# A change to a kernel

A Trainium2 kernel in raw Bass. Each change is traced through the code before it is run; then its result is given, and at the end why.

## The inputs

From the reference program:

~~~python
kernel_name = 'mk_vit_tower_d2_tok_img512_r4_921aa7'
~~~

The reference program's inputs, by name, type and shape:

~~~text
x: float32 [64, 3, 224, 224]
L0_tok_W: float32 [128, 2352]
L0_tok_b: float32 [128]
L0_tok_class_token: float32 [1, 128]
L0_tok_pos_embed: float32 [65, 128]
L0_attn_W_in: float32 [256, 128]
L0_attn_b_in: float32 [256]
L0_attn_W_out: float32 [128, 128]
L0_attn_b_out: float32 [128]
L0_attn_A: float32 [128]
L0_attn_B: float32 [128]
L0_attn_gamma: float32 [128]
L0_attn_beta: float32 [128]
L0_ffn_router_w: float32 [8, 128]
L0_ffn_router_b: float32 [8]
L0_ffn_fc1_w: float32 [8, 512, 128]
L0_ffn_fc1_b: float32 [8, 512]
L0_ffn_fc2_w: float32 [8, 128, 256]
L0_ffn_fc2_b: float32 [8, 128]
L1_attn_W_Q: float32 [128, 128]
L1_attn_b_Q: float32 [128]
L1_attn_W_K: float32 [128, 128]
L1_attn_b_K: float32 [128]
L1_attn_W_V: float32 [128, 128]
L1_attn_b_V: float32 [128]
L1_attn_W_O: float32 [128, 128]
L1_attn_b_O: float32 [128]
L1_ffn_ln1_g: float32 [128]
L1_ffn_ln1_b: float32 [128]
L1_ffn_Wq: float32 [128, 128]
L1_ffn_bq: float32 [128]
L1_ffn_Wk: float32 [128, 128]
L1_ffn_bk: float32 [128]
L1_ffn_Wv: float32 [128, 128]
L1_ffn_bv: float32 [128]
L1_ffn_Wo: float32 [128, 128]
L1_ffn_bo: float32 [128]
L1_ffn_gate_W: float32 [128, 8]
L1_ffn_gate_b: float32 [8]
L1_ffn_W1: float32 [8, 128, 512]
L1_ffn_b1: float32 [8, 512]
L1_ffn_W2: float32 [8, 512, 128]
L1_ffn_b2: float32 [8, 128]
~~~

## The kernel

This version passes the check below. Parts that the changes do not touch are left out, as marked.

~~~python
from contextlib import ExitStack
import concourse.bass as bass
from concourse import mybir
F32 = mybir.dt.float32
I32 = mybir.dt.int32
BF16 = mybir.dt.bfloat16
ALU = mybir.AluOpType
ACT = mybir.ActivationFunctionType
AX = mybir.AxisListType
D = 128
B = 64
S = 65
NP = S - 1
GI = 8
G = B // GI
GT = GI * S
TP = 104
# ... lines 18 to 21 left out
H = 8
DK = D // H
HA = DK + 1
E = 8
TOP = (2, 1)
ET = 128
NE = tuple(-(-((k * B * S + E * (ET - 1)) // ET) // 8) * 8 for k in TOP)
UNITS = (2, 4)
RING = 8
HALF = GI // 2 * S
# ... lines 32 to 35 left out
C_TOKB, C_CLS, C_BZ, C_BG, C_B, C_A = range(6)
C_ATT = 6
C_HEAD = 12
NCOL = C_HEAD + H
R_BOUT, R_GAMMA, R_BETA, R_BO0, R_BO1, R_G1, R_B1 = range(7)
NROW = 7
M_Z, M_G, M_OUT, M_ATT = 0, 1, 2, 3
NMAT = 11
# ... lines 44 to 47 left out
def build_program(nc, d):
    ctx = ExitStack()
    with ctx:
# ... lines 51 to 54 left out
        ps = ctx.enter_context(nc.psum_tensor("ps", [128, 8, 512], F32))
        h_tok = sb("h_tok", [TP, NT, D])
        xf_all = sb("xf_all", [TP, NT, D])
        mats = sb("mats", [D, NMAT, D])
        cols = sb("cols", [D, NCOL])
        rows = sb("rows", [TP, NROW, D])
        route_w = sb("route_w", [D, 2, E])
        route_b = sb("route_b", [TP, 2, E])
        bias2 = sb("bias2", [128, E, D])
        down_w = sb("down_w", [128, E, 4, D])
        ident = sb("ident", [128, 128])
# ... lines 66 to 76 left out
        maskf = sb("maskf", [S, HALF])
        maskb = sb("maskb", [S, HALF], BF16)
        ids = sb("ids", [TP, E])
        logits = sb("logits", [TP, NT, E])
# ... lines 81 to 94 left out
        keysM, at = carve(at, D, (2, GI, H, S))
        qT, at = carve(at, D, (2, GT))
        vals, at = carve(at, S, (2, GI, H, HA))
        outT, at = carve(at, D, (2, GT))
        keysT, at = carve(at, D, (GT,))
        diff, at = carve(at, S, (2, H, S))
        prob, at = carve(at, S, (2, H, S))
        probT, at = carve(at, S, (2, H, S))
# ... lines 103 to 114 left out
        for _ in range(9):
            r, at = carve(at, TP, (NT, E))
# ... lines 117 to 122 left out
        for _ in range(5):
            r, at = carve(at, TP, (E,))
            re.append(r)
        et = []
        for _ in range(3):
            r, at = carve(at, TP, (E, NT))
            et.append(r)
        counted_i = sb("counted_i", [TP, 2, E], I32)
        past, at = carve(at, 1, (max(NE), E))
# ... lines 132 to 134 left out
        xT = sb("xT", [D, GT])
# ... lines 136 to 146 left out
        tT = sb("tT", [D, GT])
        peak = sb("peak", [S, 2, H])
        rden = sb("rden", [S, H])
# ... lines 150 to 174 left out
        def load(dst, src):
            loads.append((dst, src))
        load(wp[:, 0:KF, :], d["wp"])
        load(wp[0:KR, KF, :], d["wpr"])
        load(cols[:, :], d["cols"])
        load(posT[:, :], d["posT"])
        load(mats[:, :, :], d["mats"])
# ... lines 182 to 188 left out
        names = ("patch_mm patch_read tok_turned h_saved norm_ready norm_turned normT_ready zg_mm gate_ready "
                 "bz_ready carry_ready state_ready out_mm xb_ready hb_ready out_read y_ready scaled_ready h_ready "
                 "xf_ready xf_turned xfT_ready xfT_kept logit_mm logit_ready stats_ready mean_ready "
                 "spread_ready rstd_ready shrink_step").split()
# ... lines 193 to 197 left out
        def norm_stats(dve, q, src, count):
            stats, mv = q["tiles"][0:2]
            for t in range(T):
                last = dve.bn_stats(stats[:, t, :], src[:, t, :])
# ... lines 202 to 216 left out
        def norm_apply(dve, q, dst, src, count, r=None):
# ... lines 218 to 222 left out
            for t in range(T):
                last = dve.tensor_scalar(dst[:, t, :], src[:, t, :], mv[:, t, 0:1], rstd[:, t:t + 1],
# ... lines 225 to 255 left out
        def p1_tensor(pe):
            q = p1
            def turn_tokens(g):
                pe.wait_ge(q["patch_read"], g + 1)
                after(pe, q["out_read"], g)
                for t in range(T):
                    last = pe.transpose(tok_tile(2, t), tokT[:, :, :].rearrange("p a s -> p (a s)")[:, t * TP:(t + 1) * TP],
                                        ident[:, :])
                last.then_inc(q["tok_turned"], 1)
            def turn_norm(g):
                pe.wait_ge(q["norm_ready"], g + 1)
                after(pe, q["xfT_kept"], g)
                for t in range(T):
                    last = pe.transpose(feat_tile(4, t), xn[:, 0, t, :], ident[0:TP, 0:TP])
                last.then_inc(q["norm_turned"], 1)
            def project(g):
                pe.wait_ge(q["normT_ready"], g + 1)
                pe.wait_ge(q["h_saved"], g + 1)
                for m, bank in ((M_Z, 2), (M_G, 4)):
                    for k, (o, n) in enumerate(SPLIT):
                        last = pe.matmul(ps[:, bank + k, 0:n], mats[:, m, :], xT[:, o:o + n], start=True, stop=True)
                last.then_inc(q["zg_mm"], 1)
            def project_out(g):
                pe.wait_ge(q["state_ready"], GI * g + GI)
                for t in range(T):
                    last = pe.matmul(tok_tile(2, t), state[:, :, :].rearrange("p a s -> p (a s)")[:, t * TP:(t + 1) * TP],
                                     mats[:, M_OUT, :], start=True, stop=True)
                last.then_inc(q["out_mm"], 1)
            def turn_router(g):
                pe.wait_ge(q["xf_ready"], g + 1)
                pe.wait_ge(q["gate_ready"], g + 1)
                for t in range(T):
                    last = pe.transpose(feat_tile(4, t), xf[:, t, :], ident[0:TP, 0:TP])
                last.then_inc(q["xf_turned"], 1)
            def router(g):
                pe.wait_ge(q["xfT_ready"], g + 1)
                after(pe, q["logit_ready"], g)
                for t in range(T):
                    last = pe.matmul(ps[0:TP, 6, t * E:(t + 1) * E], tT[:, t * TP:(t + 1) * TP], route_w[:, 0, :],
# ... lines 295 to 342 left out
        def p1_scalar(act):
            q = p1
            def emit(i, par):
                if has(i, 1, G + 1):
                    g = i - 1
                    act.wait_ge(q["tok_turned"], g + 1)
                    act.activation(h_tok[:, bass.ts(g, T), :], tok_psum(2), ACT.Copy).then_inc(q["h_saved"], 1)
                if has(i, 2, G + 2):
# ... lines 351 to 353 left out
                    for k, (o, n) in enumerate(SPLIT):
                        last = act.activation(tT[:, o:o + n], ps[:, 4 + k, 0:n], ACT.Copy)
                    last.then_inc(q["xfT_ready"], 1)
                    last = act.activation(xf_all[:, bass.ts(g, T), :], xf[:, :, :], ACT.Copy)
                    last.then_inc(q["xfT_kept"], 1)
                if has(i, 1, G + 1):
# ... lines 360 to 362 left out
                    for k, (o, n) in enumerate(SPLIT):
                        last = act.activation(xT[:, o:o + n], ps[:, 4 + k, 0:n], ACT.Copy)
# ... lines 365 to 367 left out
                    for k, (o, n) in enumerate(SPLIT):
                        last = act.activation(gate[:, o:o + n], ps[:, 4 + k, 0:n], ACT.Sigmoid,
                                              bias=cols[:, C_BG:C_BG + 1])
# ... lines 371 to 397 left out
        def p1_vector(dve):
            q = p1
            def emit(i, par):
# ... lines 401 to 408 left out
                if has(i, 2, G + 2):
                    g = i - 2
                    dve.wait_ge(q["logit_mm"], g + 1)
                    dve.tensor_tensor(logits[:, bass.ts(g, T), :],
                                      ps[0:TP, 6, 0:T * E].rearrange("p (t e) -> p t e", e=E),
                                      route_b[:, 0:1, :].broadcast_to([TP, T, E]), ALU.add)\
                       .then_inc(q["logit_ready"], 1)
                if has(i, 1, G + 1):
                    g = i - 1
                    dve.wait_ge(q["zg_mm"], g + 1)
                    for k, (o, n) in enumerate(SPLIT):
                        dve.tensor_scalar(bz[:, o:o + n], ps[:, 2 + k, 0:n], cols[:, C_BZ:C_BZ + 1],
                                          cols[:, C_B:C_B + 1], ALU.add, ALU.mult)
                    dve.wait_ge(q["gate_ready"], g + 1)
                    dve.tensor_scalar(ga[:, :], gate[:, :], cols[:, C_A:C_A + 1], None, ALU.mult)\
# ... lines 424 to 426 left out
                    for b in range(GI):
                        prev = state[:, (b - 1) % GI, :]
                        if b:
                            dve.wait_ge(q["state_ready"], GI * g + b)
                        dve.tensor_tensor(carried[:, :], ga[:, b * S:(b + 1) * S], prev, ALU.mult)\
# ... lines 432 to 444 left out
                    norm_apply(dve, q, xf, y, 3 * g + 2, r=kept).then_inc(q["y_ready"], 1)
                    dve.wait_ge(q["y_ready"], g + 1)
# ... lines 447 to 456 left out
                if has(i, 0, G):
# ... lines 458 to 460 left out
                    dve.scalar_tensor_tensor(out=tokT[:, :, 1:S],
                                             in0=ps[:, par, :].rearrange("p (a s) -> p a s", s=NP),
                                             scalar=cols[:, C_TOKB:C_TOKB + 1],
# ... lines 464 to 468 left out
            dve.tensor_tensor(tokT[:, 0, 0:1], cols[:, C_CLS:C_CLS + 1], posT[:, 0:1], ALU.mult).then_inc(s_const, 1)
# ... lines 470 to 491 left out
        def route_vector(dve, layer):
# ... lines 493 to 498 left out
            def wide(v):
                return v[:, :].unsqueeze(2).broadcast_to([TP, NT, E])
            idw = ids[:, :].unsqueeze(1).broadcast_to([TP, NT, E])
# ... lines 502 to 527 left out
            then(dve.tensor_copy(et[0], ps[0:TP, 1, 0:NT * E].rearrange("p (t e) -> p e t", e=E)))
            for e in range(E):
# ... lines 530 to 535 left out
            then(dve.tensor_tensor_scan(re[1], ones[:, 0:E], re[0], 0.0, ALU.mult, ALU.add))
# ... lines 537 to 539 left out
            then(dve.tensor_tensor(et[0], et[2], re[3].unsqueeze(2).broadcast_to([TP, E, NT]), ALU.add))
            then(dve.tensor_tensor(rt[6], ps[0:TP, 0, 0:NT * E].rearrange("p (t e) -> p t e", e=E),
# ... lines 542 to 547 left out
            then(dve.tensor_tensor(past[:, 0:N, :], re[1][0:1, :].unsqueeze(1).broadcast_to([1, N, E]),
                                   tile_no[:, 0:N].unsqueeze(2).broadcast_to([1, N, E]), ALU.is_le))
            then(dve.tensor_reduce(past_n[:, 0:N], past[:, 0:N, :], AX.X, ALU.add))
            dve.tensor_scalar(tile_expert[:, 0:N], past_n[:, 0:N], float(E - 1), None, ALU.min)\
               .then_inc(q["slots_ready"], 1)
        def route_tensor(pe, layer):
# ... lines 554 to 556 left out
            pe.matmul(ps[0:TP, 0, 0:NT * E], later[:, :], chosen, start=True, stop=True)
            pe.matmul(ps[0:TP, 1, 0:NT * E], ones[:, :], chosen, start=True, stop=True).then_inc(q["counted"], 1)
# ... lines 559 to 595 left out
        def expert_of(eng, t):
            return eng.value_load(tile_expert[0:1, bass.ds(t, 1)], min_val=0, max_val=E - 1)
# ... lines 598 to 621 left out
        def experts_tensor(pe, layer):
# ... lines 623 to 625 left out
            def turn_rows(t, r):
                pe.wait_ge(tile_in[r], ring_count(t, r, base, 32))
                after(pe, q["rowsT_ready"], t + (base - 1))
                pe.transpose(ps[:, 6 + r % 2, 0:ET], rows_in[:, r, :], ident[:, :]).then_inc(q["rows_turned"], 1)
# ... lines 630 to 651 left out
                    down(t, r, e)
            tiles(pe, emit, layer, -2)
        def experts_scalar(act, layer):
            q = ex
            base = NE[0] * layer
            act.activation(warm[:, :], ident[0:1, 0:1], ACT.Silu if layer == 0 else ACT.Gelu_apprx_tanh)
            def emit(t, r):
                if layer == 0 and within(t + 2, layer):
                    n, p = t + 2, r % 2
                    act.wait_ge(q["rows_turned"], n + (base + 1))
                    act.activation(rowsT[:, p, :], ps[:, 6 + p, 0:ET], ACT.Copy).then_inc(q["rowsT_ready"], 1)
                if within(t + 1, layer):
                    n, r1 = t + 1, (r + 1) % RING
                    act.wait_ge(q["up_mm"], n + (base + 1))
                    if layer == 0:
                        for c in range(2):
                            last = act.activation(silu_h[:, r1 % 2, c * ET:(c + 1) * ET],
                                                  ps[:, r1 % 2, c * ET:(c + 1) * ET], ACT.Silu,
                                                  bias=up_w[:, r1, 4 * D + c:4 * D + c + 1])
                        last.then_inc(q["silu_ready"], 1)
                    else:
                        for c in range(4):
                            last = act.activation(hid[:, r1 % 2, c, :], ps[:, r1 % 2, c * ET:(c + 1) * ET],
                                                  ACT.Gelu_apprx_tanh, bias=up_w[:, r1, 4 * D + c:4 * D + c + 1])
                        last.then_inc(q["hid_ready"], 1)
            tiles(act, emit, layer, -2)
        def experts_vector(dve, layer):
            q = ex
            base = NE[0] * layer
            def emit(t, r):
                e = expert_of(dve, t) if within(t, layer) else None
                if layer == 1 and within(t + 2, layer):
                    n, p = t + 2, r % 2
                    dve.wait_ge(q["rows_turned"], n + (base + 1))
                    dve.tensor_copy(rowsT[:, p, :], ps[:, 6 + p, 0:ET]).then_inc(q["rowsT_ready"], 1)
                if layer == 0 and within(t + 1, layer):
                    n, r1 = t + 1, (r + 1) % RING
                    dve.wait_ge(q["silu_ready"], n + 1)
                    for c in range(2):
                        last = dve.scalar_tensor_tensor(
                            out=hid[:, r1 % 2, c, :], in0=ps[:, 2 + r1 % 2, c * ET:(c + 1) * ET],
                            scalar=up_w[:, r1, 4 * D + 2 + c:4 * D + 3 + c],
                            in1=silu_h[:, r1 % 2, c * ET:(c + 1) * ET], op0=ALU.add, op1=ALU.mult)
                    last.then_inc(q["hid_ready"], 1)
                if within(t, layer):
                    dve.wait_ge(q["down_mm"], t + (base + 1))
                    if not isinstance(t, int) or t + base >= RING:
                        dve.wait_ge(tile_out[r], ring_count(t, r, base - RING, 16))
                    dve.tensor_tensor(rows_out[:, r, :], ps[:, 4 + r % 2, 0:D],
                                      bias2[:, bass.ds(e, 1), :].squeeze(1), ALU.add).then_inc(q["out_ready"], 1)
            tiles(dve, emit, layer, -2)
        def all_results(pool, layer):
            for r in range(RING):
                pool.wait_ge(tile_out[r], 16 * sum(NE[:layer + 1]) // RING)
        def gather(pool, layer, dst, index, signal):
            pool.indirect_dma_start(out=dst, out_offset=None, in_=d[f"results{layer}"],
                                    in_offset=bass.IndirectOffsetOnAxis(ap=index, axis=0)).then_inc(signal, 16)
        def last_gpsimd(pool):
            all_results(pool, 1)
            for g in range(G):
                for t in range(g * T, (g + 1) * T):
                    gather(pool, 1, got_all[:, t, :], slot[:, 0, t:t + 1], got_in[g])
        def last_count(g):
            return 16 * T * (1 + (2 * G // 2 if g < 2 else 0))
        def last_vector(dve):
            for g in range(G):
                dve.wait_ge(got_in[g], last_count(g))
                for t in range(g * T, (g + 1) * T):
                    last = dve.scalar_tensor_tensor(out=h_tok[:, t, :], in0=got_all[:, t, :],
                                                    scalar=weight[:, 0, t:t + 1], in1=h_tok[:, t, :],
                                                    op0=ALU.mult, op1=ALU.add)
                last.then_inc(s_last, 1)
        def last_sync(sp):
            for g in range(G):
                sp.wait_ge(s_last, g + 1)
                sp.dma_start(d["out"][:, g * T:(g + 1) * T, :], h_tok[:, g * T:(g + 1) * T, :]).then_inc(s_out, 16)
            sp.wait_ge(s_out, 16 * G)
        JOBS = ("f0", "f1", "t0", "t1", "k0", "k1", "q0", "q1", "v0", "v1", "g0", "g1", "g2")
        JOB_SLOT = {"f0": 2, "f1": 2, "t0": 3, "t1": 3, "k0": 4, "k1": 4, "q0": 5, "q1": 5, "v0": 6, "v1": 6,
                    "g0": 7, "g1": 7, "g2": 7}
# ... lines 732 to 738 stand in the diff
        fin = {n: sem("fin_" + n) for n in ("stats_ready", "mean_ready", "spread_ready", "rstd_ready")}
        fin["tiles"] = norm_tiles[1]
        def job_group(i, j):
# ... lines 742 to 758 stand in the diff
            n = GI * i + (m + r)
            return (not isinstance(i, int) or 0 <= n < B), n
# ... lines 761 to 766 stand in the diff
            M = M_ATT + 4 * layer
            def take(i, j):
                before = job_before(i, j, layer)
                if before:
                    pe.wait_ge(q["empty"][before[0]], before[1] + (1 + (L if before[0][0] != "g" else 0)))
            def job(i, j, par):
                g = job_group(i, j)
                gp = 1 - par
                take(i, j)
                h = int(j[1])
                half = slice(h * HALF, (h + 1) * HALF)
                tiles = range(4) if h == 0 else range(4, 5)
                if j[0] == "f":
# ... lines 780 to 803 stand in the diff
                for m in range(GI):
                    ok, n = img(i, m, 1)
                    if ok:
                        p, b = (m + 1) % 2, (m + 1) % GI
                        gp = par if m + 1 < GI else 1 - par
                        g = i if m + 1 < GI else i + 1
                        if b in (0, GI // 2):
                            pe.wait_ge(q["keysM_ready"], 2 * g + (2 * L + (1 if b == 0 else 2)))
                            pe.wait_ge(q["empty"]["q1"], g + (L + 1))
                        after(pe, q["diff_ready"], n + (N0 - 1))
                        for k in range(2):
                            bank = ps[0:S, 2 * p + k, 0:HALF]
                            if layer == 0:
                                pe.matmul(bank, identb[0:S, 0:S], maskb[:, :], start=True, stop=False)
                            last = pe.matmul(bank, qT[:, gp, b * S:(b + 1) * S],
                                             keysM[:, gp, b, 4 * k:4 * k + 4, :].rearrange("p h s -> p (h s)"),
                                             start=(layer == 1), stop=True)
                        last.then_inc(q["scores_mm"], 1)
                    ok, n = img(i, m, -2)
                    if ok:
                        pe.wait_ge(q["o_ready"], n + (N0 + 1))
                        pe.transpose(ps[:, 6, 256:256 + S], o_tok[:, m % 2, :], ident[0:S, 0:S]).then_inc(q["o_turned"], 1)
# ... lines 826 to 835 stand in the diff
                        p, b = (m - 1) % 2, (m - 1) % GI
# ... lines 837 to 842 stand in the diff
                        last.then_inc(q["av_mm"], 1)
                    for j in job_list(i, layer):
                        if JOB_SLOT[j] == m:
                            job(i, j, par)
            steps(pe, emit, AT_FIRST, AT_INNER, AT_LAST)
        def attention_scalar(act, layer):
            q = at_
            L, N0 = G * layer, B * layer
            C = C_ATT + 3 * layer
            def job(i, j, par):
                g = job_group(i, j)
                gp = 1 - par
                h = int(j[1])
                half = slice(h * HALF, (h + 1) * HALF)
                tok = slice(0, 4 * TP) if h == 0 else slice(4 * TP, GT)
# ... lines 858 to 874 stand in the diff
            def emit(i, par):
                for m in range(GI):
                    ok, n = img(i, m, -2)
                    if ok:
# ... lines 879 to 893 stand in the diff
                        act.wait_ge(q["diff_ready"], n + (N0 + 1))
                        act.activation(prob[:, p, :, :], diff[:, p, :, :], ACT.Exp, scale=DK ** -0.5)\
                           .then_inc(q["prob_ready"], 1)
                    for j in job_list(i, layer):
                        if JOB_SLOT[j] == m and j[0] in "tkqvg" and j != "g2":
                            job(i, j, par)
            steps(act, emit, AT_FIRST, AT_INNER, AT_LAST)
        def attention_vector(dve, layer):
            q = at_
            L, N0 = G * layer, B * layer
            def emit(i, par):
                nxt, prv = has(i + 1, 0, G), has(i - 1, 0, G)
                gp = 1 - par
                if nxt and layer == 0:
                    g = i + 1
                    dve.wait_ge(got_in[gp], got_count(g, gp))
                    for k in range(2):
                        for t in range(T):
                            ht = h_tok[:, bass.ds(g * T + t, 1), :].squeeze(1)
                            last = dve.scalar_tensor_tensor(out=ht, in0=got[:, gp, k, t, :],
                                                            scalar=weight[:, k, bass.ds(g * T + t, 1)], in1=ht,
                                                            op0=ALU.mult, op1=ALU.add)
                        last.then_inc(q["combined"], 1)
                        stand(dve, q["combined"], 2 * g + (k + 1))
                for m in range(GI):
                    ok, n = img(i, m, 1)
                    if ok:
                        p = (m + 1) % 2
                        banks = ps[0:S, 2 * p:2 * p + 2, 0:HALF].rearrange("p a (h s) -> p a h s", s=S)
                        dve.wait_ge(q["scores_mm"], n + (N0 + 1))
                        dve.tensor_reduce(peak[:, p, :].rearrange("p (a h) -> p a h", a=2), banks, AX.X, ALU.max)\
                           .then_inc(q["peak_ready"], 1)
                        dve.wait_ge(q["peak_ready"], n + (N0 + 1))
                        after(dve, q["prob_ready"], n + (N0 - 1))
                        dve.tensor_tensor(diff[:, p, :, :].rearrange("p (a h) s -> p a h s", a=2), banks,
                                          peak[:, p, :].rearrange("p (a h) -> p a h", a=2).unsqueeze(3)
                                          .broadcast_to([S, 2, 4, S]), ALU.subtract).then_inc(q["diff_ready"], 1)
                    ok, n = img(i, m, -1)
                    if ok:
                        av = ps[0:S, 6, 0:H * HA].rearrange("p (h a) -> p h a", a=HA)
                        dve.wait_ge(q["av_mm"], n + (N0 + 1))
                        dve.reciprocal(rden[:, :], av[:, :, DK]).then_inc(q["rden_ready"], 1)
                        dve.wait_ge(q["rden_ready"], n + (N0 + 1))
                        after(dve, q["o_turned"], n + (N0 - 1))
                        dve.tensor_tensor(o_tok[:, (m - 1) % 2, :].rearrange("p (h k) -> p h k", h=H), av[:, :, 0:DK],
                                          rden[:, :].unsqueeze(2).broadcast_to([S, H, DK]), ALU.mult)\
                           .then_inc(q["o_ready"], 1)
                    if m == 1 and nxt:
                        norm_stats(dve, q, h_tok[:, bass.ts(i + 1, T), :], i + (L + 2))
                    if m == 2 and nxt:
                        g = i + 1
                        if layer == 1:
                            after(dve, q["pool_ready"], g + (L - 1))
                        after(dve, q["full"]["t1"], g + (L - 1))
                        norm_apply(dve, q, xn[:, gp], h_tok[:, bass.ts(g, T), :], g + (L + 1)).then_inc(q["norm_ready"], 1)
                    if m == 2 and prv:
                        g = i - 1
                        dve.wait_ge(q["pool_ready"], g + (L + 1))
# ... lines 952 to 958 stand in the diff
                        dve.wait_ge(q["empty"]["f1"], g + (L + 1))
                        norm_stats(dve, fin, y, g + 1)
                    if m == 5 and prv and layer == 1:
                        g = i - 1
                        after(dve, q["full"]["g1"], g)
                        after(dve, q["t_kept"], g)
                        norm_apply(dve, fin, xf, y, g + 1).then_inc(q["y_ready"], 1)
                        dve.wait_ge(q["y_ready"], g + 1)
                        dve.tensor_tensor(y[:, :, :], xf[:, :, :],
                                          rows[:, R_G1:R_G1 + 1, :].broadcast_to([TP, T, D]), ALU.mult)\
                           .then_inc(q["y2_ready"], 1)
                    if m == 6 and prv and layer == 1:
                        g = i - 1
                        dve.wait_ge(q["y2_ready"], g + 1)
                        dve.tensor_tensor(xf[:, :, :], y[:, :, :],
                                          rows[:, R_B1:R_B1 + 1, :].broadcast_to([TP, T, D]), ALU.add)\
                           .then_inc(q["t_ready"], 1)
                    if m in (5, 6) and nxt:
                        g = i + 1
                        h = m - 5
                        dve.wait_ge(q["empty"][f"k{h}"], g + (L + 1))
                        after(dve, q["scores_mm"], GI * (g + (L - 1)))
                        for hd in range(H):
                            last = dve.tensor_scalar(keysM[:, gp, 4 * h:4 * h + 4, hd, :],
                                                     keysT[:, h * HALF:(h + 1) * HALF].rearrange("p (a s) -> p a s", s=S),
                                                     cols[:, C_HEAD + hd:C_HEAD + hd + 1], None, ALU.mult)
                        last.then_inc(q["keysM_ready"], 1)
                    if m == 7 and prv and layer == 1:
                        g = i - 1
                        dve.wait_ge(q["full"]["g2"], g + 1)
                        dve.tensor_tensor(logits[:, bass.ts(g, T), :],
                                          ps[0:TP, 7, 0:T * E].rearrange("p (t e) -> p t e", e=E),
                                          route_b[:, 1:2, :].broadcast_to([TP, T, E]), ALU.add)\
                           .then_inc(q["empty"]["g2"], 1)
            dve.memset(vals[:, :, :, :, DK:HA].rearrange("p a b h k -> p (a b h) k"), 1.0).then_inc(q["ones_ready"], 1)
            dve.wait_ge(q["ones_ready"], layer + 1)
            steps(dve, emit, AT_FIRST, AT_INNER, AT_LAST)
        def attention_gpsimd(pool, layer):
            q = at_
            L, N0 = G * layer, B * layer
            def fetch_results(g, gp):
                after(pool, q["combined"], 2 * g - 2)
                pool.tensor_copy(slot_now[:, gp, :, :], slot[:, :, bass.ds(g * T, T)]).then_inc(q["index_ready"], 1)
                stand(pool, q["index_ready"], g + 1)
                for k in range(2):
                    for t in range(T):
                        gather(pool, 0, got[:, gp, k, t, :], slot_now[:, gp, k, t:t + 1], got_in[gp])
            def emit(i, par):
                if has(i - 1, 0, G):
                    g = i - 1
                    gp = 1 - par
                    after(pool, q["empty"]["f1"], g + L)
                    src = h_tok[:, bass.ts(g, T), :] if layer == 0 else xn[:, gp]
                    row = R_BO0 + layer
                    pool.tensor_tensor(hb[:, :, :], src, rows[:, row:row + 1, :].broadcast_to([TP, T, D]),
                                       ALU.add).then_inc(q["pool_ready"], 1)
                if has(i + 1, 0, G):
                    norm_spread(pool, q, i + (L + 2))
                if has(i - 1, 0, G) and layer == 1:
                    norm_spread(pool, fin, i)
                if layer == 0 and has(i + 2, 0, G):
                    fetch_results(i + 2, par)
            if layer == 0:
                all_results(pool, 0)
                fetch_results(0, 0)
            steps(pool, emit, AT_FIRST, AT_INNER, AT_LAST)
        phases = [0]
        def barrier(eng, number):
            eng.drain().then_inc(phase_done, 1)
            eng.wait_ge(phase_done, 5 * number)
        block = ctx.enter_context(nc.Block())
        @block.sync
        def _(sp):
            p1_sync(sp)
            sp.wait_ge(s_zero, 1)
            cleared = d["slots"].rearrange("(p r) d -> p (r d)", p=128)
            for n in range(NE[0] // 4):
                sp.dma_start(cleared[:, n * 4 * D:(n + 1) * 4 * D], zeros[:, :]).then_inc(s_clear, 16)
            sp.dma_start(down_w[:, :, 0:UNITS[0], :], d["down0"]).then_inc(s_experts, 16)
            sp.dma_start(bias2[:, :, :], d["bias2_0"]).then_inc(s_experts, 16)
# ... lines 1039 to 1068 left out
        def _(act):
            for dst, src in loads:
                act.dma_start(dst, src).then_inc(s_in, 16)
# ... lines 1072 to 1104 left out
        def _(pool):
            pool.memset(zeros[:, :], 0.0).then_inc(s_zero, 1)
            pool.memset(ident[:, :], 0.0).then_inc(s_made, 1)
# ... lines 1108 to 1110 left out
            pool.affine_select(out=ident[:, :], in_=ident[:, :], compare_op=ALU.not_equal, fill=1.0, base=0,
# ... lines 1112 to 1115 left out
            pool.tensor_copy(identb[:, :], ident[:, :]).then_inc(s_made, 1)
# ... lines 1117 to 1129 left out
def kernel(**inputs):
# ... lines 1131 to 1139 left out
    def with_bias(w, b):
        return np.concatenate([w, b.reshape(E, 4, 128).transpose(0, 2, 1)], 2)
    heads = np.zeros((D, H), np.float32)
    for h in range(H):
        heads[h * DK:(h + 1) * DK, h] = 1.0
    cols = np.concatenate([np.stack([
# ... lines 1146 to 1151 left out
    mats = np.stack([win[:, :D], win[:, D:], f["L0_attn_W_out"].T]
# ... lines 1153 to 1157 left out
    arrays = {
# ... lines 1159 to 1162 left out
        "cols": cols,
        "posT": f["L0_tok_pos_embed"].T,
        "mats": mats,
        "rows": np.broadcast_to(rows, (TP, NROW, D)),
        "route_w": np.stack([f["L0_ffn_router_w"].T, f["L1_ffn_gate_W"]], 1),
        "route_b": np.broadcast_to(np.stack([f["L0_ffn_router_b"], f["L1_ffn_gate_b"]]), (TP, 2, E)),
        "bias2_0": np.broadcast_to(f["L0_ffn_fc2_b"], (128, E, D)),
        "bias2_1": np.broadcast_to(f["L1_ffn_b2"], (128, E, D)),
        "tile_no": np.arange(max(NE), dtype=np.float32)[None],
        "mask": mask,
        "ids": np.broadcast_to(np.arange(E, dtype=np.float32), (TP, E)),
# ... lines 1174 to 1190 left out
~~~

## The check

Each version is built for the chip and then run in the instruction-level simulator with its race detector on. The run must end, and the outputs must be finite and agree with the reference within bounds. A version can fail by a data race, a semaphore race, a deadlock, NaN or inf, wrong values, a read of memory that it has not written, or a refusal by the build. The simulator fills memory that was never written with NaN and refuses most reads of bytes that still belong to an earlier tile. The race detector takes semaphore waits and drains, with what follows from them, as order. Queue order serves between TensorE's matmuls and transposes, except in the row-tile case below; on another engine it does not order a compute instruction's write after an earlier compute instruction's read, whatever the distance. It also counts as data races, when nothing orders them, two engines on one PSUM bank and 32-partition quadrant, reads included; two matmuls from different row tiles of one tiling mode into one bank and quadrant; and two Pool instructions in which different Q7 cores both read or both write the same 16 partitions, the cores being counted from each operand's start partition. A wait on an engine's compute instruction covers its earlier compute instructions. Most reads of SBUF or PSUM bytes last written under another tensor's name are refused, padding included.

## Change 1, to the kernel above

~~~diff
--- before.py
+++ after.py
@@ -732,7 +732,7 @@
         at_ = {n: sem("at_" + n) for n in
                ("stats_ready mean_ready spread_ready rstd_ready norm_ready keysM_ready scores_mm peak_ready "
                 "diff_ready prob_ready turn_mm probT_ready av_mm rden_ready o_ready o_turned outT_ready "
-                "combined index_ready pool_ready y_ready y2_ready ones_ready t_ready t_kept").split()}
+                "last_turned last_kept combined index_ready pool_ready y_ready y2_ready ones_ready t_ready t_kept").split()}
         at_["full"] = {j: sem(f"full_{j}") for j in JOBS}
         at_["empty"] = {j: sem(f"empty_{j}") for j in JOBS}
         at_["tiles"] = norm_tiles[0]
@@ -742,17 +742,21 @@
             return i + 1 if j[0] in "tkqv" else i - 1
         def job_list(i, layer):
             return [j for j in JOBS if (layer or j[0] != "g") and has(job_group(i, j), 0, G)]
+        def job_bank(j):
+            return 5 if j[1] == "1" else 7
         def job_before(i, j, layer):
-            here = job_list(i, layer)
+            def same_bank(i):
+                return [k for k in job_list(i, layer) if job_bank(k) == job_bank(j)]
+            here = same_bank(i)
             at = here.index(j)
             if at:
                 return here[at - 1], job_group(i, here[at - 1])
             if isinstance(i, int):
                 if i < 0:
                     return None
-                prev = job_list(i - 1, layer)
+                prev = same_bank(i - 1)
             else:
-                prev = job_list(i, layer)
+                prev = same_bank(i)
             return (prev[-1], job_group(i - 1, prev[-1])) if prev else None
         AT_FIRST, AT_INNER, AT_LAST = (-1, 2), 4, G + 1
         def img(i, m, r):
@@ -761,6 +765,8 @@
         def got_count(g, gp):
             per = 16 * 2 * T
             return per * (g // 2 + 1) if isinstance(g, int) else (g - gp) * (per // 2) + per
+        def turned(h, n=1):
+            return ps[0:S, 4, h * S:(h + n) * S] if h < H - 1 else ps[0:S, 6, 384:384 + S]
         def attention_tensor(pe, layer):
             q = at_
             L, N0 = G * layer, B * layer
@@ -780,24 +786,24 @@
                     if h == 0:
                         pe.wait_ge(q["outT_ready"], GI * (g + (L + 1)))
                     for t in tiles:
-                        last = pe.matmul(ps[0:TP, 7, t % 4 * D:(t % 4 + 1) * D], outT[:, gp, t * TP:(t + 1) * TP],
+                        last = pe.matmul(ps[0:TP, job_bank(j), t % 4 * D:(t % 4 + 1) * D], outT[:, gp, t * TP:(t + 1) * TP],
                                          mats[:, M + 3, :], start=True, stop=True)
                 elif j[0] in "tg" and j != "g2":
                     if h == 0:
                         pe.wait_ge(*((q["norm_ready"], g + (L + 1)) if j[0] == "t" else (q["t_ready"], g + 1)))
                     src = xn[:, gp] if j[0] == "t" else xf[:, :, :]
                     for t in tiles:
-                        last = pe.transpose(ps[:, 7, t % 4 * TP:(t % 4 + 1) * TP], src[:, t, :], ident[0:TP, 0:TP])
+                        last = pe.transpose(ps[:, job_bank(j), t % 4 * TP:(t % 4 + 1) * TP], src[:, t, :], ident[0:TP, 0:TP])
                 elif j[0] in "kq":
-                    last = pe.matmul(ps[:, 7, 0:HALF], mats[:, M + (j[0] == "k"), :], xT[:, half], start=True, stop=True)
+                    last = pe.matmul(ps[:, job_bank(j), 0:HALF], mats[:, M + (j[0] == "k"), :], xT[:, half], start=True, stop=True)
                 elif j[0] == "v":
                     for a in range(GI // 2):
                         b = h * (GI // 2) + a
-                        last = pe.matmul(ps[0:S, 7, a * D:(a + 1) * D], xT[:, b * S:(b + 1) * S], mats[:, M + 2, :],
+                        last = pe.matmul(ps[0:S, job_bank(j), a * D:(a + 1) * D], xT[:, b * S:(b + 1) * S], mats[:, M + 2, :],
                                          start=True, stop=True)
                 else:
                     for t in range(T):
-                        last = pe.matmul(ps[0:TP, 7, t * E:(t + 1) * E], tT[:, t * TP:(t + 1) * TP],
+                        last = pe.matmul(ps[0:TP, job_bank(j), t * E:(t + 1) * E], tT[:, t * TP:(t + 1) * TP],
                                          route_w[:, 1, :], start=True, stop=True)
                 last.then_inc(q["full"][j], 1)
             def emit(i, par):
@@ -826,10 +832,11 @@
                     ok, n = img(i, m, 0)
                     if ok:
                         pe.wait_ge(q["prob_ready"], n + (N0 + 1))
+                        pe.transpose(turned(H - 1), prob[:, m % 2, H - 1, :], ident[0:S, 0:S])\
+                          .then_inc(q["last_turned"], 1)
                         after(pe, q["probT_ready"], n + N0)
-                        for h in range(H):
-                            last = pe.transpose(ps[0:S, 4 + h // 4, h % 4 * S:(h % 4 + 1) * S], prob[:, m % 2, h, :],
-                                                ident[0:S, 0:S])
+                        for h in range(H - 1):
+                            last = pe.transpose(turned(h), prob[:, m % 2, h, :], ident[0:S, 0:S])
                         last.then_inc(q["turn_mm"], 1)
                     ok, n = img(i, m, -1)
                     if ok:
@@ -837,6 +844,8 @@
                         gp = par if m else 1 - par
                         pe.wait_ge(q["probT_ready"], n + (N0 + 1))
                         after(pe, q["outT_ready"], n + N0)
+                        if img(i, m, 0)[0]:
+                            pe.wait_ge(q["last_kept"], n + (N0 + 2))
                         for h in range(H):
                             last = pe.matmul(ps[0:S, 6, h * HA:(h + 1) * HA], probT[:, p, h, :], vals[:, gp, b, h, :],
                                              start=True, stop=True)
@@ -858,17 +867,17 @@
                 nt = 4 if h == 0 else 1
                 act.wait_ge(q["full"][j], g + (1 if j[0] == "g" else L + 1))
                 if j[0] == "t":
-                    last = act.activation(xT[:, tok], ps[:, 7, 0:nt * TP], ACT.Copy)
+                    last = act.activation(xT[:, tok], ps[:, job_bank(j), 0:nt * TP], ACT.Copy)
                 elif j[0] == "k":
                     after(act, q["keysM_ready"], 2 * g + 2 * L)
-                    last = act.activation(keysT[:, half], ps[:, 7, 0:HALF], ACT.Identity, bias=cols[:, C + 1:C + 2])
+                    last = act.activation(keysT[:, half], ps[:, job_bank(j), 0:HALF], ACT.Identity, bias=cols[:, C + 1:C + 2])
                 elif j[0] == "q":
-                    last = act.activation(qT[:, gp, half], ps[:, 7, 0:HALF], ACT.Identity, bias=cols[:, C:C + 1])
+                    last = act.activation(qT[:, gp, half], ps[:, job_bank(j), 0:HALF], ACT.Identity, bias=cols[:, C:C + 1])
                 elif j[0] == "v":
                     last = act.activation(vals[:, gp, 4 * h:4 * h + 4, :, 0:DK],
-                                          ps[0:S, 7, :].rearrange("p (a h k) -> p a h k", a=4, h=H), ACT.Copy)
+                                          ps[0:S, job_bank(j), :].rearrange("p (a h k) -> p a h k", a=4, h=H), ACT.Copy)
                 else:
-                    last = act.activation(tT[:, tok], ps[:, 7, 0:nt * TP], ACT.Copy)
+                    last = act.activation(tT[:, tok], ps[:, job_bank(j), 0:nt * TP], ACT.Copy)
                     if h:
                         act.activation(xf_all[:, bass.ts(g, T), :], xf[:, :, :], ACT.Copy).then_inc(q["t_kept"], 1)
                 last.then_inc(q["empty"][j], 1)
@@ -879,15 +888,17 @@
                         gp = par if m > 1 else 1 - par
                         b = (m - 2) % GI
                         act.wait_ge(q["o_turned"], n + (N0 + 1))
+                        if img(i, m, 0)[0]:
+                            act.wait_ge(q["last_turned"], n + (N0 + 3))
                         act.activation(outT[:, gp, b * S:(b + 1) * S], ps[:, 6, 256:256 + S], ACT.Identity,
                                        bias=cols[:, C + 2:C + 3]).then_inc(q["outT_ready"], 1)
                     ok, n = img(i, m, 0)
                     if ok:
+                        act.wait_ge(q["last_turned"], n + (N0 + 1))
+                        act.activation(probT[:, m % 2, H - 1, :], turned(H - 1), ACT.Copy).then_inc(q["last_kept"], 1)
                         act.wait_ge(q["turn_mm"], n + (N0 + 1))
-                        for k in range(2):
-                            last = act.activation(probT[:, m % 2, 4 * k:4 * k + 4, :].rearrange("p h s -> p (h s)"),
-                                                  ps[0:S, 4 + k, 0:HALF], ACT.Copy)
-                        last.then_inc(q["probT_ready"], 1)
+                        act.activation(probT[:, m % 2, 0:H - 1, :].rearrange("p h s -> p (h s)"), turned(0, H - 1),
+                                       ACT.Copy).then_inc(q["probT_ready"], 1)
                     ok, n = img(i, m, 1)
                     if ok:
                         p = (m + 1) % 2
@@ -952,7 +963,7 @@
                         for h, (a, b) in enumerate(((0, 4), (4, 5))):
                             dve.wait_ge(q["full"][f"f{h}"], g + (L + 1))
                             dst = h_tok[:, bass.ds(g * T + a, b - a), :] if layer == 0 else y[:, a:b, :]
-                            dve.tensor_tensor(dst, ps[0:TP, 7, 0:(b - a) * D].rearrange("p (t d) -> p t d", d=D),
+                            dve.tensor_tensor(dst, ps[0:TP, job_bank(f"f{h}"), 0:(b - a) * D].rearrange("p (t d) -> p t d", d=D),
                                               hb[:, a:b, :], ALU.add).then_inc(q["empty"][f"f{h}"], 1)
                     if m == 3 and prv and layer == 1:
                         g = i - 1
~~~

### Trace

1. The hunks, in order.
- at_ semaphores: `last_turned` and `last_kept` are added.
- `job_bank(j)`: bank 5 for names ending in "1" (f1 t1 k1 q1 v1 g1), bank 7 for names ending in "0" and for g2. `job_before` now searches only jobs of the same bank.
- `turned(h)`: heads 0..6 in bank 4, columns 0:455; head 7 in bank 6, columns 384:449.
- PE jobs: output bank becomes `job_bank(j)`.
- PE turning: head 7 first with `last_turned`, then heads 0..6 with `turn_mm`.
- PE av: an extra wait on `last_kept`.
- ACT jobs: source bank becomes `job_bank(j)`.
- ACT: outT waits on `last_turned`; the probT copy becomes one for head 7 and one for heads 0..6.
- DVE: f0 and f1 are read from banks 7 and 5.

2. Shapes and space. Heads 0..6 take 7*65 = 455 fp32 columns, under 512. Bank 6 holds av in 0:136, the turned o in 256:321 and head 7 in 384:449, all disjoint. Fp32 transposes write fp32, and ACT and DVE may read PSUM. `probT[:, m % 2, 0:H - 1, :]` is a contiguous run of 455. These are legal, and no SBUF is added.

3. Bank 6 is now shared by more accesses. Take slot x, a middle image. PE waits `o_ready` >= x-1 (image x-2), so DVE has read av(x-2), then turns o(x-2). It waits `prob_ready` for x and turns head 7 of x. Can ACT still be reading bank 6? In slot x-1, PE's av(x-2) waited `after(pe, q["outT_ready"], n + N0)`, which covers outT(x-3), and `last_kept` n+2 = x, which covers the head 7 copy of x-1. It cannot.

4. ACT in slot x waits `o_turned` for x-2 and `last_turned` n+3 = x+1, so both PE writes have ended before it reads outT(x-2). It then copies head 7. PE's av(x-1) waits `last_kept` n+2 = x+1. A wait on an ACT instruction covers its earlier ones, the outT read included. DVE reads av(x-1) only after `av_mm`. No two engines meet in bank 6.

5. First trips. x=0: there is no o and no av; PE turns head 7 of 0 and ACT copies it. x=1: does PE turn head 7 of 1 while ACT still reads head 7 of 0? PE waits `prob_ready` for 1, and ACT issues that Exp after the copy of 0, so the copy is covered. Last trips: at x=64 `img(i, m, 0)[0]` is false, so the extra waits are dropped on both sides; there is no head 7 write to guard.

6. Is there a cycle? ACT's outT(x-2) needs `last_turned` of x. That needs `prob_ready` of x, which ACT gave in slot x-1, and `o_ready` of x-2 from DVE. PE's head 7 turn stands before the `probT_ready` wait. PE's `last_kept` wait needs only ACT work whose inputs PE has already issued. No cycle appears here.

7. probT reuse. ACT writes head 7 of probT[x%2] before waiting on `turn_mm`. The earlier reader is av(x-2), which PE issued in slot x-1, before the turn of x, so `last_turned` covers it. Bank 4 is rewritten after `probT_ready` of x-1, the read of heads 0..6. These accesses are ordered.

8. Job banks. Within each bank the chain holds. For layer 1 in a middle step, bank 7 runs f0, t0, k0, q0, v0, g0, g2, then the next f0; bank 5 runs f1, t1, k1, q1, v1, g1, then the next f1. At dynamic i=2, f0 waits `empty` of g2 with group i-2 = 0, count 1, which exists from step 1. At i=0 the previous same-bank job is v0 or v1 of step -1. At i=8 in layer 0 the previous is f0 or f1 of step 7. The counts agree.

9. The single chain also carried SBUF order, so each consumer has to be looked at. k0 now waits only `empty` of t0. It reads xT 0:260, and t0 writes 0:416: enough. k1 reads 260:520 and waits `empty` of t1, which covers t0 on ACT. q and v follow k in the same bank, with the same halves. t0's rewrite of xT waits `full` of t0, which follows the last v1 on PE. f1 follows f0's `outT_ready` wait on PE. Pool's `after` on `empty` f1 covers f0 on DVE. keysM waits `empty` of k0 and k1 each; scores wait `empty` of q1, which covers q0. These close.

10. Does g2 still wait for all of tT? g2 runs
`for t in range(T): last = pe.matmul(ps[0:TP, job_bank(j), t * E:(t + 1) * E], tT[:, t * TP:(t + 1) * TP],`
with T=5 (GT=520, TP=104), so t=4 reads tT[:, 416:520]. On ACT that range is written by g1: `tok = ... slice(4 * TP, GT)`, `act.activation(tT[:, tok], ps[:, job_bank(j), 0:nt * TP], ACT.Copy)`, followed by the increment of `empty["g1"]`.

11. Before the change, g2's predecessor was g1, so `take` waited `empty["g1"]`. Now `same_bank(i)` for g2 is f0, t0, k0, q0, v0, g0, g2, and `here[at - 1]` is g0. PE in slot 7 of layer 1 turns g0's four tiles, turns g1's tile into bank 5, waits `empty["g0"]` >= g+1, and issues five matmuls. The final `else` branch has no wait of its own.

12. Could another wait order it? ACT signals `empty["g0"]` before it even waits `full["g1"]`, so that semaphore covers nothing of g1. PE waits on nothing else between the g1 transpose and g2. PE queue order does not order ACT's write. For group 0 (step i=1) the read of tT[:, 416:520] is thus unordered with ACT's write, and so for every later group. The bytes were written under tT in the first phase, so the read is not of unwritten memory.

13. The remaining places: DVE's logits read of bank 7 waits `full["g2"]`, and the next f0 waits `empty["g2"]`. The next g0 write of tT follows `full["g0"]`, after the older g2. Nothing else is open.

14. Weighing: the bank 6 and bank 4 rearrangement is guarded, and layer 0, having no g jobs, shows no fault. In layer 1, g2's fifth matmul reads a slice of tT that ACT writes with no wait between, on every schedule. The race detector should report it at the first g2; stale values would be only a consequence. The forecast is a data race on tT between TensorE and ScalarE.

Verdict before the run: it fails with a data race (chance of passing: 3 in 100).

### Result

The version failed with a data race.

~~~text
RaceCondition: Single-core race (core 0)
READ(tT) without proper synchronization with prior op WRITE(tT) which is Activation instruction #702, but this READ is only synchronized with Activation instructions through #701.
Prior Instruction I-8297 : ACT Activation wait:S[full_g1]>=1 out=[dt.float32@tT_set+416:[[520, 128], [1, 104]]] in=[dt.float32@ps_set+2560:[[4096, 128], [1, 104]], 0, 1, 0] func=ActivationFunctionType.Copy  update:S[empty_g1]++1
Current Instruction I-4819 :  PE Matmult out=[dt.float32@ps_set+3616:[[4096, 104], [1, 8]]] in=[dt.float32@route_w_set+8:[[16, 128], [1, 8]], dt.float32@tT_set+416:[[520, 128], [1, 104]]] start_tensor_calc=True stop_tensor_calc=True tile_size=(128, 128) tile_position=(0, 0)  update:S[full_g2]++1
~~~

## Trying a fix

Steps 10 to 12 found it: Activation #702, waiting `full_g1` >= 1, writes tT+416; #701 is g0's copy; the Matmult at ps+3616 is g2 with t = 4. A repair can make g2 wait for `empty["g1"]` at g + 1, keeping the two bank chains.

~~~diff
--- before.py
+++ after.py
@@ -803,4 +803,5 @@
                                          start=True, stop=True)
                 else:
+                    pe.wait_ge(q["empty"]["g1"], g + 1)
                     for t in range(T):
                         last = pe.matmul(ps[0:TP, job_bank(j), t * E:(t + 1) * E], tT[:, t * TP:(t + 1) * TP],
~~~

The wait covers g1's copy and, through ScalarE's earlier instructions, g0's. The g jobs run only in layer 1, so group g needs count g + 1 without `L`. ScalarE copies g1 after `full["g1"]`, which TensorE signals before g2, so no cycle arises. The next g1 increment follows this wait through TensorE. Banks 4, 5 and 6 appear guarded; a later fault that the first report hid is the remaining risk. Chance of passing: 90 in 100.

The patched version passed the check.

The run confirms that one added wait in g2's branch ends the report and that nothing else fails the check; it was not run on a chip. The patch cures the fault and keeps both bank chains. Since only t = 4 reads what g1 writes, it gives up the freedom of g2's first four matmuls to run beside g1's copy; a wait before t = 4 alone would keep it, untested.

## Why change 1 failed

The deciding rule is on the Trainium skill's big-picture page: engines are ordered only by semaphores, and unsynchronised access to the same memory is a real hazard. Before the change, the single chain through `job_before` gave g2 the predecessor g1, so the wait that freed the bank also ordered the data. A chip could feed stale columns to the router for the fifth token tile of a group; how often was not measured.

The trace in hindsight. Steps 10 to 12 decided it, and step 12 placed the first race at group 0, as the run reported. The patched version leaves the bank 4 and bank 6 scheme of steps 3 to 7 as it was, so its pass also settles those doubts for the checker, deadlock included. It adds no wait for the xT readers, so the orders that step 9 counted as enough passed as they stood.

To carry over. When a chain of jobs through one PSUM bank is split over two banks, list for each job, and for the copy that empties its bank, every SBUF slice it reads or overwrites, and find what orders it after the earlier writes there and, where it overwrites, after the earlier reads too, because the old chain may have ordered data as well as the bank.
